# A change to a kernel

A Trainium2 kernel in raw Bass. Each change is traced through the code before it is run; then its result is given, and at the end why.

## The reference

~~~python
import numpy as np
import jax
import jax.numpy as jnp
def _softmax(x, axis=-1):
    return jax.nn.softmax(x, axis=axis)
def _gelu(x):
    return jax.nn.gelu(x, approximate=True)
def _silu(x):
    return jax.nn.silu(x)
def _sigmoid(x):
    return jax.nn.sigmoid(x)
def _layernorm(x, axis=-1, eps=1e-05):
    m = jnp.mean(x, axis=axis, keepdims=True)
    v = jnp.var(x, axis=axis, keepdims=True)
    return (x - m) / jnp.sqrt(v + eps)
def _scatter_add(tgt, idx, src, axis=0):
    return tgt.at[idx].add(src)
def _segment_sum(src, seg, n):
    return jax.ops.segment_sum(src, seg, n)
kernel_name = 'mk_prb_d1_jaxref_r8_1df775'
def setup_inputs(seed: int=0):
    np.random.seed(seed)
    _w = jnp.asarray
    def _L0_attn_setup():
        import jax, jax.numpy as jnp
        import numpy as np
        B, T, D, H = (4, 256, 128, 16)
        HD = D // H
        EPS = 1e-05
        NEG = 10000000000.0
        key = jax.random.key(seed)
        k1, k2, k3 = jax.random.split(key, 3)
        return {'target': jax.random.normal(k1, (B, T, D), dtype=jnp.float32), 'w_qkv': jax.random.normal(k2, (D, 3 * D), dtype=jnp.float32) * 0.02, 'w_proj': jax.random.normal(k3, (D, D), dtype=jnp.float32) * (0.02 / np.sqrt(24.0)), 'b_proj': jnp.zeros((D,), dtype=jnp.float32), 'ln_gamma': jnp.ones((D,), dtype=jnp.float32), 'ln_beta': jnp.zeros((D,), dtype=jnp.float32)}
    _L0_attn_in = _L0_attn_setup()
    def _L0_ffn_setup():
        import jax, jax.numpy as jnp
        import numpy as np
        E, D, MULT, K = (8, 128, 4, 2)
        B, S = (4, 256)
        H = MULT * D
        key = jax.random.key(seed)
        k0, k1, k2, k3 = jax.random.split(key, 4)
        x = jax.random.normal(k0, (B, S, D), dtype=jnp.float32)
        Wr = jax.random.normal(k1, (E, D), dtype=jnp.float32) * D ** (-0.5)
        W1 = jax.random.normal(k2, (E, D, H), dtype=jnp.float32) * D ** (-0.5)
        b1 = jnp.zeros((E, H), dtype=jnp.float32)
        W2 = jax.random.normal(k3, (E, H, D), dtype=jnp.float32) * H ** (-0.5)
        b2 = jnp.zeros((E, D), dtype=jnp.float32)
        return {'x': x, 'Wr': Wr, 'W1': W1, 'b1': b1, 'W2': W2, 'b2': b2}
    _L0_ffn_in = _L0_ffn_setup()
    _d = {'L0_attn_target': _L0_attn_in['target'], 'L0_attn_w_qkv': _L0_attn_in['w_qkv'], 'L0_attn_w_proj': _L0_attn_in['w_proj'], 'L0_attn_b_proj': _L0_attn_in['b_proj'], 'L0_attn_ln_gamma': _L0_attn_in['ln_gamma'], 'L0_attn_ln_beta': _L0_attn_in['ln_beta'], 'L0_ffn_Wr': _L0_ffn_in['Wr'], 'L0_ffn_W1': _L0_ffn_in['W1'], 'L0_ffn_b1': _L0_ffn_in['b1'], 'L0_ffn_W2': _L0_ffn_in['W2'], 'L0_ffn_b2': _L0_ffn_in['b2']}
    _x0 = _d['L0_attn_target']
    _d['L0_attn_target'] = jax.random.normal(jax.random.fold_in(jax.random.key(seed), 1), (32, 256, 128), dtype=_x0.dtype)
    del _x0
    return _d
def reference(L0_attn_target, L0_attn_w_qkv, L0_attn_w_proj, L0_attn_b_proj, L0_attn_ln_gamma, L0_attn_ln_beta, L0_ffn_Wr, L0_ffn_W1, L0_ffn_b1, L0_ffn_W2, L0_ffn_b2):
    def _L0_attn_ref(target, w_qkv, w_proj, b_proj, ln_gamma, ln_beta):
        import jax, jax.numpy as jnp
        import numpy as np
        B, T, D, H = (4, 256, 128, 16)
        HD = D // H
        EPS = 1e-05
        NEG = 10000000000.0
        b, t, d = target.shape
        resid = target
        qkv = target @ w_qkv
        q, k, v = jnp.split(qkv, 3, axis=-1)
        q = q.reshape(b, t, H, HD).transpose(0, 2, 1, 3)
        k = k.reshape(b, t, H, HD).transpose(0, 2, 1, 3)
        v = v.reshape(b, t, H, HD).transpose(0, 2, 1, 3)
        scores = jnp.einsum('bhqd,bhkd->bhqk', q, k) * (1.0 / np.sqrt(HD))
        causal = (jnp.arange(t)[:, None] >= jnp.arange(t)[None, :]).astype(scores.dtype)
        scores = scores * causal - (1.0 - causal) * NEG
        attn = jax.nn.softmax(scores, axis=-1)
        out = jnp.einsum('bhqk,bhkd->bhqd', attn, v)
        out = out.transpose(0, 2, 1, 3).reshape(b, t, d)
        proj = out @ w_proj + b_proj
        x = proj + resid
        mu = jnp.mean(x, axis=-1, keepdims=True)
        var = jnp.var(x, axis=-1, keepdims=True)
        return (x - mu) * jax.lax.rsqrt(var + EPS) * ln_gamma + ln_beta
    def _L0_ffn_ref(x, Wr, W1, b1, W2, b2):
        import jax, jax.numpy as jnp
        import numpy as np
        E, D, MULT, K = (8, 128, 4, 2)
        B, S = (4, 256)
        H = MULT * D
        probs = jax.nn.softmax(jnp.einsum('bsd,ed->bse', x, Wr), axis=-1)
        topv, topi = jax.lax.top_k(probs, K)
        combine = jnp.sum(topv[..., None] * jax.nn.one_hot(topi, E, dtype=x.dtype), axis=2)
        def body(acc, params):
            w1, bb1, w2, bb2, ce = params
            h = jax.nn.gelu(jnp.einsum('bsd,dh->bsh', x, w1) + bb1, approximate=False)
            y = jnp.einsum('bsh,hd->bsd', h, w2) + bb2
            return (acc + ce[..., None] * y, None)
        cE = jnp.moveaxis(combine, -1, 0)
        out, _ = jax.lax.scan(body, jnp.zeros_like(x), (W1, b1, W2, b2, cE))
        return out
    x = L0_attn_target
    xn = _layernorm(x, axis=-1)
    x = x + _L0_attn_ref(xn, L0_attn_w_qkv, L0_attn_w_proj, L0_attn_b_proj, L0_attn_ln_gamma, L0_attn_ln_beta) + _L0_ffn_ref(xn, L0_ffn_Wr, L0_ffn_W1, L0_ffn_b1, L0_ffn_W2, L0_ffn_b2)
    return x
_drawn_inputs = setup_inputs
def setup_inputs(seed=0):
    import zlib
    import numpy as np
    out = dict(_drawn_inputs(seed))
    spreads = {'L0_attn_b_proj': (0.0, 0.1),
     'L0_attn_ln_gamma': (1.0, 0.2),
     'L0_attn_ln_beta': (0.0, 0.1),
     'L0_ffn_b1': (0.0, 0.544),
     'L0_ffn_b2': (0.0, 0.371)}
    factors = {'L0_attn_w_qkv': 8.0, 'L0_attn_w_proj': 8.0}
    for name, (base, spread) in spreads.items():
        noise = np.random.default_rng([zlib.crc32(name.encode()), seed]).standard_normal(out[name].shape)
        drawn = base * np.exp(spread * noise) if base else spread * noise
        out[name] = jnp.asarray(drawn.astype(out[name].dtype))
    for name, factor in factors.items():
        out[name] = (out[name] * factor).astype(out[name].dtype)
    return out
~~~

## The kernel

This version passes the check below. Parts that the changes do not touch are left out, as marked.

~~~python
from contextlib import ExitStack
import concourse.bass as bass
from concourse import mybir
F32 = mybir.dt.float32
F16 = mybir.dt.float16
BF16 = mybir.dt.bfloat16
I32 = mybir.dt.int32
U32 = mybir.dt.uint32
ALU = mybir.AluOpType
ACT = mybir.ActivationFunctionType
AX = mybir.AxisListType
P = 128
def attention_and_moe(nc, x, w_qkv, w_proj, b_proj, gamma, beta, w_router, w1, b1, w2, b2, out):
    B, T, D = x.shape
    E, _, HID = w1.shape
    H = 16
    HD = D // H
    QT = T // P
    NT = B * QT
    HC = HID // P
    G, J = 4, 4
    ROWS = P // J
    SHIFT_ROW = 3
    LN_EPS = 1e-5
    SCALE = 1.0 / HD ** 0.5
    SHIFT_UNIT = 64.0
    MASKED = 32768.0
    S = 2 * P
    NS = B * T * 2 // S + E
    SW = D + 5
    NOWHERE = float(1 << 29)
    CHUNKS = 4
    TC = NT // CHUNKS
    assert D == P and QT == 2 and HD == 8 and G * J == H and ROWS == 4 * HD
    ctx = ExitStack()
    with ctx:
        def sb(name, shape, dt=F32):
            return ctx.enter_context(nc.sbuf_tensor(name, shape, dt))
        def sem(name):
            return ctx.enter_context(nc.semaphore(name))
        qk_rows = nc.dram_tensor("qk_rows", [2, 2, P, 4, T], F16).ap()
        parts_dram = nc.dram_tensor("parts_dram", [2 * B * T + NS * S, D], F32).ap()
        x_slots = nc.dram_tensor("x_slots", [NS * S, SW], F32).ap()
# ... lines 44 to 87 left out
        PIECES = E
# ... lines 89 to 106 left out
        BITS = (E - 1).bit_length()
        UNROLL = 8
        FIELDS = UNROLL + 2
        RUNS = NS // UNROLL + 1
# ... lines 111 to 130 left out
        Y_BUFS, DEST_BUFS = 4, 8
# ... lines 132 to 135 left out
        LAST_CHUNKS, PART_BUFS = 8, 4
        LC = NT // LAST_CHUNKS
        parts = xn_rows[:, :, :].rearrange("p t d -> p (t d)")[:, 0:NT * D].rearrange("p (b t d) -> p b t d", b=PART_BUFS, d=2 * D)
        wide = [ctx.enter_context(nc.psum_tensor(f"wide{i}", [P, 1024], F32)) for i in range(2)]
        logits = wide[0][:, 0:NT * E].rearrange("p (t e) -> p t e", e=E)
        bank = {n: ctx.enter_context(nc.psum_tensor(f"bank_{n}", [P, 512], F32)) for n in ("maxA", "maxB", "head", "misc")}
# ... lines 142 to 200 left out
        y_ready = sem("y_ready")
        placed = [sem(f"placed{u}") for u in range(DEST_BUFS)]
        parts_loaded = [sem(f"parts_loaded{u}") for u in range(PART_BUFS)]
        parts_added = sem("parts_added")
        out_ready = sem("out_ready")
        out_stored = sem("out_stored")
        PROJECT, MAXIMA, SOFT, FINISH, LAST = range(5)
        SEND = SOFT
        STAGES = 5
        USES = [
# ... lines 211 to 220 left out
        LAST_AFTER, SUM_AFTER, SEND_AFTER = "shift", "s0", ("m0", "s2")
        TAIL = 24
        assert (TAIL - STAGES + 1) % 2 == 0
        SCORES = [(0, (0,)), (0, (1,)), (1, (0, 1)), (0, (2,)), (0, (3,)), (1, (2, 3))]
        def has(s, stage):
            return 0 <= s - stage < B if isinstance(s, int) else True
        def use(s, what):
            name = next(n for n, w, _ in USES if w == what)
            mine = [(w, h) for n, w, h in USES if n == name]
            at = [w for w, h in mine if has(s, h)].index(what)
            per_stage = [(h, sum(x == h for _, x in mine)) for h in range(STAGES)]
            if isinstance(s, int):
                return name, at + sum(n * min(max(s - h, 0), B) for h, n in per_stage)
            return name, s * len(mine) + (at - sum(n * h for h, n in per_stage))
        def buf(name):
            return wide[int(name[-1])] if name.startswith("wide") else bank[name]
        def room(eng, s, what):
            name, before = use(s, what)
            if not isinstance(before, int) or before > 0:
                eng.wait_ge(emptied[name], before)
            return buf(name), filled[name]
        def full(eng, s, what):
            name, before = use(s, what)
            eng.wait_ge(filled[name], before + 1)
            return buf(name), emptied[name]
        def made(eng, s, what):
            name, before = use(s, what)
            eng.wait_ge(emptied[name], before + 1)
        def later(eng, sem_, count, when):
            if when:
                eng.wait_ge(sem_, count)
        def beyond(s, n):
            return s > n if isinstance(s, int) else True
        def steps(eng, step, after=((), ()), first_tile=None, written_out=False):
            experts = None
            first_whole = STAGES - 1 if not written_out else TAIL
            count = TAIL - first_whole
# ... lines 258 to 270 left out
        def experts_of(eng, i):
            return eng.value_load(packed_i[0:1, 0, bass.ds(i, 1)], min_val=0, max_val=(1 << FIELDS * BITS) - 1)
        def expert_of(experts, k, back):
            return (experts >> BITS * (k + 2 - back)) & (E - 1)
        def tiles(eng, step, load=True, experts=None, begun=0):
            for s in range(begun, UNROLL):
                step(s, s, experts)
            with eng.Fori(0, NS // UNROLL - 1) as i:
                experts = experts_of(eng, i + 1) if load else None
                for k in range(UNROLL):
                    step(i * UNROLL + (UNROLL + k), k, experts)
            experts = experts_of(eng, NS // UNROLL) if load else None
            step(NS, 0, experts)
            step(NS + 1, 1, experts)
        def first(s):
            return s < NS if isinstance(s, int) else True
        def hides(s):
            return 1 <= s <= NS if isinstance(s, int) else True
        def pieces(s):
            if not isinstance(s, int):
                return ()
            return [i for i in range(PIECES) if s == TAIL + i + (i == PIECES - 1)]
        def sends(s, what):
            if s < TAIL:
                places = SEND_AFTER
                begin = 2 * (s - SEND)
            else:
                places = ("m0", "s1", "s3") if (s - TAIL) % 2 == 0 else SEND_AFTER
                begin = 2 * (TAIL - SEND) + (5 * (s - TAIL) + 1) // 2
            return [t for u, t in enumerate(range(begin, begin + len(places))) if places[u] == what and 0 <= t < NT]
        def part_of(i, low):
            w, at = 2 * (2 * i // PIECES) + low, 2 * HID * (i % (PIECES // 2))
            return w_parts[:, w, at:at + 2 * HID]
        def second(s):
            return s >= 2 if isinstance(s, int) else True
        GROUPS = NT // 4
        ACT_GROUPS = 12
        ROUTER_SCALE = 64.0
        BETA_PARTS = 8
        ROUTE_PICKED = 11
        EXPERTS_PACKED = 16
        ROUTE_DONE = 38
        MOMENTS = [(0, 8), (8, 16), (16, 32), (32, 48), (48, 64)]
        assert NT == 64 and 4 * ACT_GROUPS == MOMENTS[-1][0]
        EARLY_AFTER = 4
        TRANSPOSED = ("maxA", "maxB", "head")
        def transposed(g):
            return bank[TRANSPOSED[g % 3]]
        def part_of_group(g, w):
            return xnT16[:, 2 * g:2 * g + 2, w, :]
        def wait_normed(eng, g):
            if g < ACT_GROUPS:
                eng.wait_ge(normed_act, g + 1)
            else:
                eng.wait_ge(normed_dve, g - ACT_GROUPS + 1)
        block = ctx.enter_context(nc.Block())
        @block.sync
        def _(sp):
# ... lines 329 to 332 left out
            def load_piece(i):
                w = w1[2 * i:2 * i + 2].rearrange("e p h -> p e h") if i < PIECES // 2 else \
                    w2[2 * i - PIECES:2 * i + 2 - PIECES].rearrange("e (c p) d -> p (e c) d", p=P)
                sp.dma_start(piece[i % 2].rearrange("p (a b) -> p a b", b=w.shape[2]), w).then_inc(piece_loaded[i % 2], 16)
            def fill_slots():
                sp.wait_ge(fill_ready, 1)
                xs = x_slots.rearrange("(c p r) d -> c p (r d)", c=16, p=P)
                for c in range(16):
                    sp.dma_start(xs[c, :, :], fill[:, :, :].rearrange("p r d -> p (r d)")).then_inc(slots_filled, 16)
                with nc.allow_non_contiguous_dma(reason="biases by hidden unit, once"):
                    sp.dma_start(b1_all[:, :, :], b1.rearrange("e (c p) -> p e c", p=P)).then_inc(expert_weights, 16)
                sp.dma_start(b2_twice[:, :, :], b2.rearrange("(o e) d -> o e d", o=1).to_broadcast([2, E, D])).then_inc(expert_weights, 16)
                for i in range(2):
                    load_piece(i)
            def load_half(b, par, h):
                gs = slice(2 * h, 2 * h + 2)
                qr = qk_rows[par, 0, :, :, :].rearrange("(g j d) t q -> j (d t) g q", g=G, j=J)
                kr = qk_rows[par, 1, :, :, :].rearrange("(g jd) t q -> (jd t) g q", g=G)
                for j in range(J):
                    rows = slice(ROWS * j, ROWS * (j + 1))
                    sp.dma_start(q_diag[rows, par, gs, j, :], qr[j, :, gs, :]).then_inc(half_loaded[h], 16)
                sp.dma_start(k_cat[:, par, gs, :], kr[:, gs, :]).then_inc(half_loaded[h], 16)
# ... lines 355 to 396 left out
            def tile(s, k, experts):
                quad = k % 4
                if not first(s):
                    return
                later(sp, xg_used, s * 2 - 6, beyond(s, 3))
                sp.nop(nofuse=True)
                sp.dma_start(xg[:, quad, :, :], x_slots[bass.ds(s * S, S), :].rearrange("(t p) d -> p t d", p=P)).then_inc(xg_loaded[quad], 16)
            tiles(sp, tile, load=False)
            for u in range(DEST_BUFS):
                sp.wait_ge(placed[u], 32 * (NS // DEST_BUFS))
            both = parts_dram[0:2 * B * T, :].rearrange("(t p c) d -> p t (c d)", p=P, c=2)
            for c in range(LAST_CHUNKS):
# ... lines 409 to 412 left out
        def _(pool):
# ... lines 414 to 432 left out
            pool.affine_select(out=mask16[:, :], in_=mask16[:, :], compare_op=ALU.is_ge, fill=-MASKED, base=0,
                               pattern=[[-1, P]], channel_multiplier=1).then_inc(consts, 1)
            pool.affine_select(out=after16[:, :], in_=after16[:, :], compare_op=ALU.is_gt, fill=-1.0, base=0,
                               pattern=[[1, P]], channel_multiplier=-1).then_inc(consts, 1)
            pool.iota(order[:, :], pattern=[[-1, E]], base=E, channel_multiplier=0,
                      allow_small_or_imprecise_dtypes=True).then_inc(consts, 1)
            pool.iota(tile_start[:, :], pattern=[[S, NS]], base=0, channel_multiplier=0,
                      allow_small_or_imprecise_dtypes=True).then_inc(consts, 1)
            pool.iota(xn_rows[:, :, D + 1], pattern=[[2 * P, NT]], base=0, channel_multiplier=2,
                      allow_small_or_imprecise_dtypes=True).then_inc(consts, 1)
            pool.memset(xn_rows[:, :, D + 3], 1.0).then_inc(consts, 1)
            pool.iota(minus_row[:, :], pattern=[[0, 1]], base=0, channel_multiplier=-1,
                      allow_small_or_imprecise_dtypes=True).then_inc(consts, 1)
            pool.iota(spare_row[:, :], pattern=[[P, NS * 2]], base=2 * B * T, channel_multiplier=1,
                      allow_small_or_imprecise_dtypes=True).then_inc(consts, 1)
            pool.memset(fill[:, :, :], 0.0).then_inc(consts, 1)
            pool.wait_ge(consts, 24)
            pool.memset(fill[:, :, D + 1], NOWHERE).then_inc(fill_ready, 1)
            pool.memset(q_diag[:, 0, :, :, :], 0.0).then_inc(consts, 1)
            for c, (begin, end) in enumerate(MOMENTS):
                pool.wait_ge(var_ready, c + 1)
                pool.tensor_tensor(rstd[:, begin:end], var[:, begin:end], half[:, 0:end - begin], ALU.pow).then_inc(rstd_ready, 1)
                if c == 1:
                    pool.wait_ge(w_high, 1)
                    pool.tensor_tensor(w16[:, 1, :], wqkv[:, :], w16[:, 0, :], ALU.subtract).then_inc(w_low, 1)
                    pool.memset(q_diag[:, 1, :, :, :], 0.0).then_inc(consts, 1)
                elif c == 2:
                    pool.memset(v_aug[:, :, :, :, :], 0.0).then_inc(consts, 1)
                    pool.wait_ge(consts, 27)
                    pool.memset(v_aug[:, :, :, :, HD:HD + 1], 1.0).then_inc(consts, 1)
            for c in range(BETA_PARTS):
                tiles_ = slice(NT // BETA_PARTS * c, NT // BETA_PARTS * (c + 1))
                wait_normed(pool, 2 * c + 1)
                pool.tensor_tensor(x_all[:, tiles_, :], x_all[:, tiles_, :],
                                   beta_bc[:, :].rearrange("p (o d) -> p o d", o=1).to_broadcast([P, NT // BETA_PARTS, D]), ALU.add).then_inc(offset_ready, 1)
            def send_tile(t):
                for c in range(2):
                    pool.indirect_dma_start(out=x_slots, out_offset=bass.IndirectOffsetOnAxis(ap=slot_i[:, t, c:c + 1], axis=0),
                                            in_=xn_rows[:, t, :], in_offset=None).then_inc(sent[t % 2], 16)
            def mask(s, u):
                made(pool, s, f"s{u}")
                pool.nop(nofuse=True)
                n, width = (J, T) if SCORES[u][0] == 0 else (2 * J, P)
                part = probs[:, u, :].rearrange("p (j q) -> p j q", q=width)[:, :, 0:P]
                pool.affine_select(out=part, in_=part, compare_op=ALU.is_ge, fill=0.0, base=0,
                                   pattern=[[0, n], [1, P]], channel_multiplier=-1).then_inc(probs_ready, 1)
            def sums(s):
                b = s - FINISH
                if has(s - 1, FINISH):
                    made(pool, s - 1, "proj")
                pool.tensor_tensor(xpb[:, :, :], xn_all[:, bass.ds(b * QT, QT), :],
                                   bproj_bc[:, :].rearrange("p (o d) -> p o d", o=1).to_broadcast([P, QT, D]), ALU.add).then_inc(xpb_ready, 1)
            def step(s, par):
                if isinstance(s, int) and s == SEND:
                    pool.wait_ge(slots_filled, 256)
                    pool.wait_ge(route, ROUTE_DONE)
                for _, what, stage_ in USES:
                    if what[0] == "s" and what != "shift" and has(s, SOFT):
                        mask(s, int(what[1:]))
                    for t in sends(s, what):
                        send_tile(t)
                    if what == SUM_AFTER and has(s, FINISH):
                        sums(s)
                if has(s, FINISH):
                    b = s - FINISH
                    pool.wait_ge(mv2_ready, b * 3 + 3)
                    pool.tensor_tensor(rstd2[:, :], mv2[:, :, 1], half[:, 0:QT], ALU.pow).then_inc(rstd2_ready, 1)
            steps(pool, step, written_out=True)
            def tile(s, k, experts):
                if second(s):
                    of = (k - 2) % DEST_BUFS
                    pool.wait_ge(y_ready, s * 2 - 2)
                    pool.nop(nofuse=True)
                    for t in range(2):
                        pool.indirect_dma_start(out=parts_dram, out_offset=bass.IndirectOffsetOnAxis(ap=dest[:, of, t:t + 1].bitcast(U32), axis=0),
                                                in_=y[:, of % Y_BUFS, t, :], in_offset=None).then_inc(placed[of], 16)
            tiles(pool, tile, load=False)
        @block.scalar
        def _(act):
            act.dma_start(wqkv[:, :], w_qkv).then_inc(weights_loaded, 16)
            act.dma_start(wp[:, :], w_proj).then_inc(weights_loaded, 16)
            act.dma_start(wr[:, :], w_router).then_inc(weights_loaded, 16)
            act.dma_start(bproj_bc[:, :], b_proj.rearrange("(o d) -> o d", o=1).to_broadcast([P, D])).then_inc(weights_loaded, 16)
            act.dma_start(gamma_bc[:, :], gamma.rearrange("(o d) -> o d", o=1).to_broadcast([P, D])).then_inc(weights_loaded, 16)
            act.dma_start(beta_bc[:, :], beta.rearrange("(o d) -> o d", o=1).to_broadcast([P, D])).then_inc(weights_loaded, 16)
            act.wait_ge(weights_loaded, 96)
            act.activation(w16[:, 0, :], wqkv[:, :], ACT.Copy).then_inc(w_high, 1)
            act.wait_ge(wrT_filled, 1)
            act.activation(wr16[:, 0, :], bank["head"][:, 0:E], ACT.Copy, scale=ROUTER_SCALE).then_inc(wr_high, 1)
            def high_group(g):
                act.wait_ge(xnT_filled, g + 1)
                act.activation(part_of_group(g, 0), transposed(g)[:, :].rearrange("p (b q) -> p b q", b=2), ACT.Copy).then_inc(x_high, 1)
            def exp_of_logits():
                act.wait_ge(less_top, 2)
                act.activation(prob[:, :, :], prob[:, :, :], ACT.Exp, scale=1.0 / ROUTER_SCALE).then_inc(exp_router, 1)
                act.activation(top[:, 1, :], top[:, 1, :], ACT.Exp, scale=1.0 / ROUTER_SCALE).then_inc(exp_router, 1)
            def copy(s, what, dst, cols, rows=P, scale=1.0):
                ps, empty = full(act, s, what)
                act.activation(dst, ps[0:rows, 0:cols], ACT.Copy, scale=scale).then_inc(empty, 1)
            def exp(s, u):
                ps, empty = full(act, s, f"s{u}")
                act.activation(probs[:, u, :], ps[:, :], ACT.Exp, scale=SCALE).then_inc(empty, 1)
            def step(s, par):
                for _, what, stage_ in USES:
                    if not has(s, stage_):
                        pass
                    elif what == "qk":
                        ps, _ = full(act, s, what)
                        later(act, rows_stored, s * 16, beyond(s, 0))
                        act.activation(split[:, 0:5:4, :], ps[:, :].rearrange("p (c q) -> p c q", c=2), ACT.Copy).then_inc(qk_hi_ready, 1)
                    elif what == "v":
                        ps, empty = full(act, s, what)
                        act.activation(v_aug[:, 1 - par, :, :, 0:HD],
                                       ps[:, 0:QT * D].rearrange("p (t h d) -> p t h d", t=QT, h=H), ACT.Copy).then_inc(empty, 1)
                    elif what in ("o0", "o1"):
                        ps, empty = full(act, s, what)
                        half_ = int(what[1:])
                        act.activation(o_T[:, 2 * half_:2 * half_ + 2, :], ps[:, :], ACT.Copy).then_inc(empty, 1)
                    elif what == "onT":
                        copy(s, what, o_nT[:, :], T)
                    elif what == "shift":
                        copy(s, what, shift_T[:, :], T, rows=H, scale=1.0 / SHIFT_UNIT)
                    elif what[0] == "s":
                        exp(s, int(what[1:]))
                for i in pieces(s):
                    act.wait_ge(piece_loaded[i % 2], 16 * (i // 2 + 1))
                    act.activation(part_of(i, 0), piece[i % 2], ACT.Copy).then_inc(piece_high, 1)
            def hidden(s, par, e, half_):
                act.wait_ge(h_filled, s * 2 + (half_ + 1))
                for c in range(HC // 2 * half_, HC // 2 * (half_ + 1)):
                    act.activation(hT[:, par, c, :], wide[par][:, S * c:S * (c + 1)], ACT.Gelu,
                                   bias=b1_all[:, bass.ds(e, 1), c:c + 1].rearrange("p a b -> p (a b)")).then_inc(h_ready, 1)
            def high_hidden(s, par, half_):
                cs = slice(HC // 2 * half_, HC // 2 * (half_ + 1))
                act.wait_ge(h_ready, s * HC + HC // 2 * (half_ + 1))
                act.activation(hT_parts[:, par, 0, cs, :], hT[:, par, cs, :], ACT.Copy).then_inc(h_high, 1)
            def tile(s, k, experts):
                quad = k % 4
                par = quad % 2
                if hides(s):
                    hidden(s - 1, 1 - par, expert_of(experts, k, 1), 0)
                if first(s):
                    act.wait_ge(xg_T_filled, s + 1)
                    act.activation(xgT[:, par, 0, :], bank[("maxA", "misc")[par]][:, 0:S], ACT.Copy).then_inc(xg_T_high, 1)
                if hides(s):
                    high_hidden(s - 1, 1 - par, 0)
                    hidden(s - 1, 1 - par, expert_of(experts, k, 1), 1)
                if second(s):
                    of = (k - 2) % DEST_BUFS
                    before = (k - 2 - Y_BUFS) % DEST_BUFS
                    later(act, placed[before], (s - k) * 4 + (32 if k >= 2 + Y_BUFS else 0), beyond(s, 1 + Y_BUFS))
                    act.wait_ge(xg_used, s * 2 - 2)
                    act.wait_ge(y_filled, s - 1)
                    for t in range(2):
                        act.activation(y[:, of % Y_BUFS, t, :], bank[("head", "maxB")[par]][:, D * t:D * (t + 1)], ACT.Copy,
                                       scale=chosen[:, of, t, 0:1]).then_inc(y_ready, 1)
            def first_tile():
                act.wait_ge(expert_weights, 32)
                act.wait_ge(packing, EXPERTS_PACKED)
                experts = experts_of(act, 0)
                tile(0, 0, experts)
                return experts
# ... lines 595 to 614 left out
        def _(dve):
            V = nc.vector
            dve.wait_ge(consts, 23)
            V.tensor_reduce(is_edge[:, :], head_edge[:, :], axis=AX.X, op=ALU.max).then_inc(prep, 1)
            dve.wait_ge(prep, 1)
            V.tensor_scalar(split[:, 7, :], split[:, 7, :], is_edge[:, :], SHIFT_UNIT, ALU.add, ALU.mult).then_inc(prep, 1)
            def normalise_group(g):
                for t in range(4 * g, 4 * g + 4):
                    ins = V.tensor_scalar(xn_all[:, t, :], x_all[:, t, :], mean[:, t:t + 1], rstd[:, t:t + 1], ALU.subtract, ALU.mult)
                ins.then_inc(normed_dve, 1)
            def low_group(g):
                dve.wait_ge(x_high, g + 1)
                V.tensor_tensor(part_of_group(g, 1), transposed(g)[:, :].rearrange("p (b q) -> p b q", b=2), part_of_group(g, 0),
                                ALU.subtract).then_inc(x_low, 1)
            def low_router():
                dve.wait_ge(wr_high, 1)
                V.scalar_tensor_tensor(out=wr16[:, 1, :], in0=bank["head"][:, 0:E], scalar=ROUTER_SCALE, in1=wr16[:, 0, :],
                                       op0=ALU.mult, op1=ALU.subtract).then_inc(wr_low, 1)
            def tiles_moments(begin, end):
                for t in range(begin, end):
                    if t % 8 == 0:
                        dve.wait_ge(x_loaded[t // 8], 16)
                    V.bn_stats(stats[:, t, :], x_all[:, t, :]).then_inc(prep, 1)
            prep_count = 2
            def moments(c):
# ... lines 640 to 645 left out
                V.tensor_tensor(dev[:, cols], me, mo, ALU.subtract).then_inc(prep, 1)
                V.tensor_tensor(var[:, cols], se, so, ALU.add).then_inc(prep, 1)
                V.tensor_tensor(mean[:, cols], me, mo, ALU.add).then_inc(prep, 1)
                dve.wait_ge(prep, prep_count + 1)
                V.tensor_tensor(dev[:, cols], dev[:, cols], dev[:, cols], ALU.mult).then_inc(prep, 1)
                dve.wait_ge(prep, prep_count + 4)
                V.scalar_tensor_tensor(out=var[:, cols], in0=dev[:, cols], scalar=D / 4.0, in1=var[:, cols],
                                       op0=ALU.mult, op1=ALU.add).then_inc(prep, 1)
                dve.wait_ge(prep, prep_count + 5)
                V.scalar_tensor_tensor(out=var[:, cols], in0=var[:, cols], scalar=1.0 / D, in1=eps[:, 0:end - begin],
                                       op0=ALU.mult, op1=ALU.add).then_inc(var_ready, 1)
                prep_count += 5
            def offsets(c):
                cols = slice(*MOMENTS[c])
                dve.wait_ge(rstd_ready, c + 1)
                V.scalar_tensor_tensor(out=offset[:, cols], in0=mean[:, cols], scalar=-0.5, in1=rstd[:, cols],
                                       op0=ALU.mult, op1=ALU.mult).then_inc(moments_ready, 1)
            route_count = 0
            def then(ins):
                nonlocal route_count
                route_count += 1
                ins.then_inc(route, 1)
                dve.wait_ge(route, route_count)
            def over_experts(a):
                return a.rearrange("p (t o) -> p t o", o=1).to_broadcast([P, NT, E])
            def over_tiles(a, n_):
                return a.rearrange("p (o e) -> p o e", o=1).to_broadcast([P, n_, E])
            def picks():
# ... lines 674 to 676 left out
                for c in range(2):
                    of = (logits, others)[c]
                    then(V.tensor_reduce(top[:, c, :], of[:, :, :], axis=AX.X, op=ALU.max))
                    then(V.tensor_tensor(is_top16[:, :, :], of[:, :, :], over_experts(top[:, c, :]), ALU.is_equal))
                    then(V.tensor_tensor(key16[:, :, :], is_top16[:, :, :], over_tiles(order16[:, :], NT), ALU.mult))
                    then(V.tensor_reduce(best[:, c, :], key16[:, :, :], axis=AX.X, op=ALU.max))
                    then(V.tensor_tensor(pick16[:, c, :, :], over_tiles(order16[:, :], NT), over_experts(best[:, c, :]), ALU.is_equal))
                    if c == 0:
                        then(V.scalar_tensor_tensor(out=others[:, :, :].rearrange("p t e -> p (t e)"),
                                                    in0=pick16[:, 0, :, :].rearrange("p t e -> p (t e)"), scalar=-FAR,
                                                    in1=wide[0][:, 0:NT * E], op0=ALU.mult, op1=ALU.add))
                assert route_count == ROUTE_PICKED + 1, route_count
            def places():
                nonlocal route_count
                V.tensor_tensor(prob[:, :, :], logits[:, :, :], over_experts(top[:, 0, :]), ALU.subtract).then_inc(less_top, 1)
                V.tensor_tensor(top[:, 1, :], top[:, 1, :], top[:, 0, :], ALU.subtract).then_inc(less_top, 1)
                then(V.tensor_scalar(xn_rows[:, :, D + 4], best[:, 0, :], -1.0, float(E), ALU.mult, ALU.add))
                dve.wait_ge(route_counts, 1)
                total = wide[1][:, 512:1024]
                then(V.tensor_reduce(padded[:, :], total.rearrange("p (t e) -> p e t", e=E), axis=AX.X, op=ALU.add))
                then(V.tensor_scalar(padded_i[:, :], padded[:, :], float(S - 1), None, ALU.add))
                then(V.tensor_scalar(padded_i[:, :], padded_i[:, :], S.bit_length() - 1, None, ALU.logical_shift_right))
                then(V.tensor_scalar(padded[:, :], padded_i[:, :], float(S), None, ALU.mult))
                then(V.tensor_tensor_scan(ends[:, :], ones[:, 0:E], padded[:, :], 0.0, ALU.mult, ALU.add))
                then(V.tensor_tensor(padded[:, :], ends[:, :], padded[:, :], ALU.subtract))
                for e in range(E):
                    V.tensor_tensor_scan(place[:, :, e], ones[:, :], total.rearrange("p (t e) -> p t e", e=E)[:, :, e],
                                         padded[:, e:e + 1], ALU.mult, ALU.add).then_inc(route, 1)
                    route_count += 1
                dve.wait_ge(exp_router, 2)
                then(V.tensor_reduce(red[:, :], prob[:, :, :], axis=AX.X, op=ALU.add))
                then(V.tensor_tensor(rank[:, :, :], wide[1][:, 0:512].rearrange("p (t e) -> p t e", e=E), place[:, :, :], ALU.add))
                for c in range(2):
                    V.tensor_tensor((others, place)[c][:, :, :], pick16[:, c, :, :], rank[:, :, :], ALU.mult).then_inc(route, 1)
# ... lines 711 to 714 left out
                for c in range(2):
                    V.tensor_reduce(slot[:, c, :], (others, place)[c][:, :, :], axis=AX.X, op=ALU.add).then_inc(route, 1)
                    route_count += 1
                for c in range(2):
# ... lines 719 to 722 left out
            def then_pack(ins):
                nonlocal packing_count
                packing_count += 1
                ins.then_inc(packing, 1)
                dve.wait_ge(packing, packing_count)
            def pack_experts():
                dve.wait_ge(slots_filled, 256)
                then_pack(V.tensor_tensor(past[:, :, :], tile_start[:, :].rearrange("p (t o) -> p t o", o=1).to_broadcast([P, NS, E]),
                                     over_tiles(ends[:, :], NS), ALU.is_ge))
                then_pack(V.tensor_reduce(expert[:, :], past[:, :, :], axis=AX.X, op=ALU.add))
                then_pack(V.tensor_scalar(padded_experts[:, 2:2 + NS], expert[:, :], float(E - 1), None, ALU.min))
                for j in range(FIELDS):
                    u, place = divmod(j, FIELDS // 2)
# ... lines 736 to 738 left out
                    else:
                        then_pack(V.scalar_tensor_tensor(out=packed[:, u, :], in0=field, scalar=float(1 << BITS * place), in1=packed[:, u, :],
                                                    op0=ALU.mult, op1=ALU.add))
                then_pack(V.tensor_copy(packed_i[:, :, :], packed[:, :, :]))
                then_pack(V.tensor_scalar(packed_i[:, 1, :], packed_i[:, 1, :], BITS * FIELDS // 2, None, ALU.logical_shift_left))
                then_pack(V.tensor_tensor(packed_i[:, 0, :], packed_i[:, 0, :], packed_i[:, 1, :], ALU.bitwise_or))
                assert packing_count == EXPERTS_PACKED, packing_count
            FAR = 1e38
            def maximum(s, m):
                ps, empty = full(dve, s, f"m{m}")
                g, u = divmod(m, 3)
                if u == 0:
                    dst, nh = shift[:, 0, :, g], 4
                else:
                    dst, nh = shift[:, 1, 2 * (u - 1):2 * u, g], 2
                V.tensor_reduce(dst, ps[:, :].rearrange("p (j k) -> p j k", j=nh), axis=AX.X, op=ALU.max,
                                negate=True).then_inc(empty, 1)
            def normalise(s, t):
                ps, empty = full(dve, s, f"oT{t}")
                heads = ps[:, :].rearrange("p (h r) -> p h r", r=ROWS)
                V.reciprocal(rden[:, :], heads[:, :, HD]).then_inc(rden_ready, 1)
                dve.wait_ge(rden_ready, (s - FINISH) * 2 + (t + 1))
                V.tensor_tensor(o_n[:, t, :, :], heads[:, :, 0:HD],
                                rden[:, :].rearrange("p (h o) -> p h o", o=1).to_broadcast([P, H, HD]), ALU.mult).then_inc(empty, 1)
            def low_parts(s):
                ps, empty = full(dve, s, "qk")
                dve.wait_ge(qk_hi_ready, s + 1)
                V.tensor_tensor(split[:, 2:6:3, :], ps[:, :].rearrange("p (c q) -> p c q", c=2),
                                split[:, 0:5:4, :], ALU.subtract).then_inc(empty, 1)
                V.tensor_copy(split[:, 1:7:5, :], split[:, 0:5:4, :]).then_inc(qk_high_ready, 1)
            def add_and_measure(s):
                b = s - FINISH
                ps, empty = full(dve, s, "proj")
                dve.wait_ge(xpb_ready, b * 1 + 1)
                V.tensor_tensor(x2[:, :, :], ps[:, 0:QT * D].rearrange("p (t d) -> p t d", t=QT), xpb[:, :, :], ALU.add).then_inc(empty, 1)
                made(dve, s, "proj")
                for t in range(QT):
# ... lines 776 to 780 left out
                dve.wait_ge(mv2_ready, b * 3 + 2)
                V.tensor_scalar(mv2[:, :, 1], mv2[:, :, 1], LN_EPS, None, ALU.add).then_inc(mv2_ready, 1)
            def last(s):
                b = s - LAST
                for t in range(QT):
                    V.scalar_tensor_tensor(out=y2[:, t, :], in0=x2[:, t, :], scalar=mv2[:, t, 0:1], in1=gamma_bc[:, :],
                                           op0=ALU.subtract, op1=ALU.mult).then_inc(y2_ready, 1)
                dve.wait_ge(rstd2_ready, b * 1 + 1)
                for t in range(QT):
                    dve.wait_ge(y2_ready, b * 2 + (t + 1))
                    mine = x_all[:, bass.ds(b * QT + t, 1), :].rearrange("p a d -> p (a d)")
                    V.scalar_tensor_tensor(out=mine, in0=y2[:, t, :], scalar=rstd2[:, t:t + 1], in1=mine,
                                           op0=ALU.mult, op1=ALU.add).then_inc(res_ready, 1)
            def step(s, par):
                for _, what, stage_ in USES:
# ... lines 796 to 813 left out
            def low_piece(i):
                dve.wait_ge(piece_high, i + 1)
                V.tensor_tensor(part_of(i, 1), piece[i % 2], part_of(i, 0), ALU.subtract).then_inc(piece_low, 1)
            def split_b2():
                dve.wait_ge(rows_stored, 16 * B)
                dve.wait_ge(expert_weights, 32)
                V.memset(b2_parts[:, :, :], 0.0).then_inc(b2_ready, 1)
                V.tensor_copy(b2_high[0:2, :, :], b2_twice[:, :, :]).then_inc(b2_ready, 1)
                dve.wait_ge(b2_ready, 2)
                V.scalar_tensor_tensor(out=b2_parts[0:2, :, :], in0=b2_high[0:2, :, :], scalar=minus_row[:, :], in1=b2_twice[:, :, :],
                                       op0=ALU.mult, op1=ALU.add).then_inc(b2_ready, 1)
            def low_hidden(s, par, half_):
                cs = slice(HC // 2 * half_, HC // 2 * (half_ + 1))
                if half_ == 0:
                    dve.wait_ge(h_high, s + 1)
                else:
                    dve.wait_ge(h_ready, s * HC + HC)
                    V.tensor_copy(hT_parts[:, par, 0, cs, :], hT[:, par, cs, :]).then_inc(h_high_2, 1)
                    dve.wait_ge(h_high_2, s + 1)
                V.tensor_tensor(hT_parts[:, par, 1, cs, :], hT[:, par, cs, :], hT_parts[:, par, 0, cs, :],
                                ALU.subtract).then_inc(h_parts_ready, 1)
            def tile(s, k, experts):
                quad = k % 4
                par = quad % 2
                if first(s):
# ... lines 839 to 842 left out
                    dve.wait_ge(choosing, s + 1)
                    V.tensor_tensor(chosen[:, k, :, :], chosen[:, k, :, :], xg[:, quad, :, D:D + 2], ALU.add).then_inc(xg_used, 1)
                    dve.wait_ge(xg_T_high, s + 1)
                    V.tensor_tensor(xgT[:, par, 1, :], bank[("maxA", "misc")[par]][:, 0:S], xgT[:, par, 0, :], ALU.subtract).then_inc(xg_T_ready, 1)
                    later(dve, placed[k], (s - k) * 4, beyond(s, DEST_BUFS - 1))
                    dve.wait_ge(xg_used, s * 2 + 1)
                    V.tensor_tensor(dest[:, k, :], chosen[:, k, :, 1], spare_row[:, bass.ds(s * 2, 2)], ALU.min).then_inc(xg_used, 1)
# ... lines 850 to 878 left out
            cols = slice(*MOMENTS[4])
            V.tensor_scalar(mean[:, cols], mean[:, cols], 0.5, None, ALU.mult).then_inc(prep, 1)
            prep_count += 1
            dve.wait_ge(prep, prep_count)
# ... lines 883 to 888 left out
            dve.wait_ge(offset_ready, BETA_PARTS)
            steps(dve, step, after=((), (places,)), first_tile=lambda: tile(0, 0, None))
            tiles(dve, tile, load=False, begun=1)
            for c in range(LAST_CHUNKS):
                mine = parts[:, c % PART_BUFS, :, :]
                here = x_all[:, LC * c:LC * (c + 1), :]
                dve.wait_ge(parts_loaded[c % PART_BUFS], 16 * (c // PART_BUFS + 1))
                V.tensor_tensor(mine[:, :, 0:D], mine[:, :, 0:D], mine[:, :, D:2 * D], ALU.add).then_inc(parts_added, 1)
                dve.wait_ge(parts_added, c + 1)
                V.tensor_tensor(here, here, mine[:, :, 0:D], ALU.add).then_inc(out_ready, 1)
        @block.tensor
        def _(pe):
            M = nc.tensor.matmul
# ... lines 902 to 904 left out
            PRODUCTS = ((0, 0), (0, 1), (1, 0))
            def router(g):
                pe.wait_ge(x_low, g + 1)
                for t in range(4 * g, 4 * g + 4):
                    for n_, (xp, wp_) in enumerate(PRODUCTS):
                        last = M(logits[:, t, :], xnT16[:, t // 2, xp, P * (t % 2):P * (t % 2 + 1)], wr16[:, wp_, :],
                                 start=(n_ == 0), stop=(n_ == 2), skip_group_check=True)
                if g == GROUPS - 1:
                    last.then_inc(logits_filled, 1)
            def count_picks():
                pe.wait_ge(route, ROUTE_PICKED + 1)
                for n_, counting in enumerate((after16, ones16)):
                    for c in range(2):
                        last = M(wide[1][:, 512 * n_:512 * (n_ + 1)], counting[:, :], pick16[:, c, :, :].rearrange("p t e -> p (t e)"),
                                 start=(c == 0), stop=(c == 1))
                last.then_inc(route_counts, 1)
            def step(s, par):
# ... lines 922 to 935 left out
                def maxima(m):
                    ps, fill_ = room(pe, s, f"m{m}")
                    g, u = divmod(m, 3)
                    qt, js, keys = (0, range(J), P) if u == 0 else (1, (2 * u - 2, 2 * u - 1), T)
                    for n_, j in enumerate(js):
                        M(ps[:, keys * n_:keys * (n_ + 1)], q_diag[:, 1 - par, g, j, P * qt:P * (qt + 1)],
                          k_cat[:, 1 - par, g, 0:keys], start=(n_ == 0), stop=False, skip_group_check=True)
                    nh = len(js)
                    dst = ps[:, :].rearrange("p (j k) -> p j k", j=nh)[:, :, keys - P:keys]
                    M(dst, ident16[:, :], mask16[:, :].rearrange("p (o k) -> p o k", o=1).to_broadcast([P, nh, P]),
                      start=False, stop=True, skip_group_check=True).then_inc(fill_, 1)
                def values(half_, of, count):
                    ps, fill_ = room(pe, s, f"o{half_}")
                    first_ = 3 * half_
                    pe.wait_ge(probs_ready, count)
                    for n_ in range(2):
                        g = 2 * half_ + n_
                        for kt in range(QT):
                            for j in range(J):
                                if kt == 0:
                                    p_, dst = probs[:, first_ + n_, T * j:T * (j + 1)], ps[32 * j:32 * (j + 1), T * n_:T * (n_ + 1)]
                                else:
                                    at = 512 * n_ + P * j
                                    p_, dst = probs[:, first_ + 2, at:at + P], ps[32 * j:32 * (j + 1), T * n_ + P:T * (n_ + 1)]
                                last = M(dst, v_aug[:, of, kt, J * g + j, :], p_, start=(kt == 0), stop=(kt == 1),
                                         skip_group_check=True)
                    last.then_inc(fill_, 1)
                def project_qk():
                    ps, fill_ = room(pe, s, "qk")
                    for c in range(2):
                        for n_, (wp_, xp) in enumerate(PRODUCTS):
                            last = M(ps[:, T * c:T * (c + 1)], w16[:, wp_, D * c:D * (c + 1)],
                                     xnT16[:, bass.ds(s, 1), xp, :].rearrange("p a q -> p (a q)"), start=(n_ == 0), stop=(n_ == 2))
                    last.then_inc(fill_, 1)
                def project_v():
                    ps, fill_ = room(pe, s, "v")
                    for t in range(QT):
                        for n_, (xp, wp_) in enumerate(PRODUCTS):
                            last = M(ps[:, D * t:D * (t + 1)], xnT16[:, bass.ds(s - 1, 1), xp, P * t:P * (t + 1)].rearrange("p a q -> p (a q)"),
                                     w16[:, wp_, 2 * D:3 * D], start=(n_ == 0), stop=(n_ == 2))
                    last.then_inc(fill_, 1)
                def transpose_sums(t):
                    ps, fill_ = room(pe, s, f"oT{t}")
                    if t == 0:
                        made(pe, s, "o1")
                    for g in range(G):
                        last = nc.tensor.transpose(ps[:, P * g:P * (g + 1)], o_T[:, g, P * t:P * (t + 1)], ident[:, :])
                    last.then_inc(fill_, 1)
                def transpose_shifts():
                    made(pe, s, "m10")
                    made(pe, s, "m11")
                    ps, fill_ = room(pe, s, "shift")
                    for t in range(QT):
                        last = nc.tensor.transpose(ps[0:H, P * t:P * (t + 1)],
                                                   shift[:, t, :, :].rearrange("p j g -> p (j g)"), ident[:, :])
                    last.then_inc(fill_, 1)
                def transpose_normed():
                    made(pe, s, "oT1")
                    ps, fill_ = room(pe, s, "onT")
                    for t in range(QT):
                        last = nc.tensor.transpose(ps[:, P * t:P * (t + 1)], o_n[:, t, :, :].rearrange("p h d -> p (h d)"), ident[:, :])
                    last.then_inc(fill_, 1)
                def project_out():
                    made(pe, s, "onT")
                    ps, fill_ = room(pe, s, "proj")
                    for t in range(QT):
                        last = M(ps[:, D * t:D * (t + 1)], o_nT[:, P * t:P * (t + 1)], wp[:, :], start=True, stop=True)
                    last.then_inc(fill_, 1)
# ... lines 1004 to 1026 left out
            def all_emptied(names):
                for name in names:
                    pe.wait_ge(emptied[name], B * sum(n == name for n, _, _ in USES))
            def tile(s, k, experts):
# ... lines 1031 to 1039 left out
                if second(s):
                    later(pe, y_ready, s * 2 - 6, beyond(s, 3))
                    results = bank[("head", "maxB")[par]]
                    for t in range(2):
                        M(results[:, D * t:D * (t + 1)], one_rows[:, :], b2_parts[:, bass.ds(e_2, 1), :].rearrange("p a d -> p (a d)"),
                          start=(t == 0), stop=False, skip_group_check=True)
                    for c in range(HC):
                        if c % 2 == 0:
                            pe.wait_ge(h_parts_ready, s * 2 + (c // 2 - 3))
                        for t in range(2):
                            for n_, (hp, wp_) in enumerate(PRODUCTS):
                                last = M(results[:, D * t:D * (t + 1)], hT_parts[:, par, hp, c, P * t:P * (t + 1)],
                                         w2_parts[:, wp_, bass.ds(e_2, 1), c, :].rearrange("p a d -> p (a d)"),
                                         start=False, stop=(c == HC - 1 and n_ == 2), skip_group_check=True)
                    last.then_inc(y_filled, 1)
                if first(s):
# ... lines 1056 to 1062 left out
            def first_tile():
                all_emptied(("maxA", "wide0"))
                pe.wait_ge(piece_low, PIECES)
                pe.wait_ge(b2_ready, 3)
                pe.wait_ge(packing, EXPERTS_PACKED)
                experts = experts_of(pe, 0)
                tile(0, 0, experts)
                return experts
# ... lines 1071 to 1090 left out
_INS = {
# ... lines 1092 to 1095 left out
def kernel(**inputs):
    import numpy as np
    from concourse import bacc
    from concourse.bass_utils import run_bass_kernel_spmd
    nc = bacc.Bacc("TRN2", target_bir_lowering=False, num_devices=1)
    arrays, args = {}, {}
    for name, short in _INS.items():
        a = np.ascontiguousarray(inputs[name])
        arrays[f"in_{short}"] = a
        args[short] = nc.dram_tensor(f"in_{short}", a.shape, mybir.dt.from_np(a.dtype), kind="ExternalInput").ap()
    out = nc.dram_tensor("out_0", inputs["L0_attn_target"].shape, F32, kind="ExternalOutput").ap()
# ... lines 1107 to 1110 left out
~~~

## The check

Each version is built for the chip and then run in the instruction-level simulator with its race detector on. The run must end, and the outputs must be finite and agree with the reference within bounds. A version can fail by a data race, a semaphore race, a deadlock, NaN or inf, wrong values, a read of memory that it has not written, or a refusal by the build. The simulator fills memory that was never written with NaN and refuses most reads of bytes that still belong to an earlier tile.

## Change 1, to the kernel above

~~~diff
--- before.py
+++ after.py
@@ -505,7 +505,7 @@
                     pool.nop(nofuse=True)
                     for t in range(2):
                         pool.indirect_dma_start(out=parts_dram, out_offset=bass.IndirectOffsetOnAxis(ap=dest[:, of, t:t + 1].bitcast(U32), axis=0),
-                                                in_=y[:, of % Y_BUFS, t, :], in_offset=None).then_inc(placed[of], 16)
+                                                in_=y[:, of % Y_BUFS, t, :], in_offset=None, bounds_check=2 * B * T - 1, oob_is_err=False).then_inc(placed[of], 16)
             tiles(pool, tile, load=False)
         @block.scalar
         def _(act):
~~~

### Trace

1. The one hunk is in Pool's `tile`. The scatter `pool.indirect_dma_start(out=parts_dram, ...)` gains `bounds_check=2 * B * T - 1, oob_is_err=False`. It touches `parts_dram`, the indices `dest[:, of, t:t + 1]`, the source `y[:, of % Y_BUFS, t, :]` and the semaphores `placed[0..7]`. No instruction is added or removed.

2. Numbers. B = 32 and T = 256, so 2·B·T = 16384 and the bound is 16383. S = 256 and NS = 16384 / 256 + 8 = 72. `parts_dram` has 16384 + 72·256 = 34816 rows.

3. Which indices reach the scatter? DVE writes `dest[:, k, :]` as min(`chosen[:, k, :, 1]`, `spare_row[:, ds(s*2, 2)]`).
- The `spare_row` iota has base 16384, step 128 and channel multiplier 1, so column j, partition p holds 16384 + 128j + p.
- Tile 0 gets 16384..16639, tile 36 gets 25600..25855, and tile 71 gets 34560..34815.
- `chosen[..., 1]` receives `xg[:, quad, :, D+1]` plus a term set in left-out lines.
- For a real token, column D+1 comes from the iota `[[2 * P, NT]]` with multiplier 2, which gives 256t + 2p, at most 16382.
- For an empty slot it is `NOWHERE` = 2^29 from `fill`, so the minimum picks the spare row, which is at least 16384.
The lines that form the added term (839 to 842) are left out.

4. Does the bound cut off a real row? The reader is `both = parts_dram[0:2 * B * T, :]`, viewed as `(t p c) d` with c = 2. A token therefore owns rows 256t + 2p + c, and the last is 63·256 + 254 + 1 = 16383, which equals the bound.
If the bound is the largest allowed index, row 16383 is written. If it were exclusive, row 16383 would stay unwritten and be read in the last chunk. The Trainium skill does not say which reading holds. The value size − 1 is the form of an inclusive limit, and under it rows 0..16383 all pass.

5. Does anyone read the rows that are now dropped? Rows 16384..34815 were written only as a dump for padding slots. The printed read is limited to `[0:2 * B * T]`. With 16384 real picks in 18432 slots, 2048 rows are skipped and none of them lies in `both`. The load lines 409 to 412 are left out, but the view they draw on ends at row 16383.

6. Uniqueness of indices. The Trainium skill, in "DMA: Bandwidth & Descriptors", requires destination indices to be unique within one scatter. Real rows are one per token and pick. Dropping the spare rows can only remove writes, so no duplicate arises.

7. Do the `placed` counts still add up? Pool's step s ≥ 2 uses `of = (k - 2) % 8` and issues two DMAs of 16 each.
- s = 2 raises `placed[0]` to 32, and s = 10 raises it to 64.
- s = 72 (k = 0) uses `placed[6]` and s = 73 (k = 1) uses `placed[7]`.
- Steps 2..73 make 72 tiles, 9 per semaphore, so each ends at 288. SP waits for `32 * (72 // 8)` = 288.
- DVE at s = 8, k = 0 waits `placed[0]` ≥ 32. ACT at s = 6 has `before` = 0 and waits 0 + 32. Both match.
These waits and increments are textually unchanged.

8. Can a scatter with every row skipped fail to increment? Padded expert counts sum to between 64 and 72 tiles, so trailing tiles, and whole halves of partly filled tiles, can be entirely out of bounds. The same DMA page states that a Pool-issued DMA has all 16 engines post their +1 whatever the transfer shape. The Trainium skill does not describe skipped rows as such. The increment is attached to the DMA through `.then_inc(placed[of], 16)`, and `oob_is_err=False` asks for a skip instead of an abort. This gives no certain hang.

9. Ordering and legality. The indirect DMA remains on GpSimd, with an SBUF source, a DRAM destination and U32 indices. Pool's `wait_ge(y_ready, s * 2 - 2)` still precedes the reads of `y`. `dest` is covered through ACT's `wait_ge(xg_used, s * 2 - 2)` ahead of the `y_ready` increments. Reuse of `y` and `dest` is guarded by the `placed` waits of step 7. The bound is a Python integer constant, used in straight code and in the `Fori` body. How the builder holds it across 20 or more call sites is not printed, so a register or argument refusal remains possible but is not shown.

10. Weighing. No certain fault was found. The riskiest access is the read of row 16383 and its neighbours through `both`. It is closed by `bounds_check=2 * B * T - 1` admitting 0..16383 and by `sp.wait_ge(placed[u], 288)`. The remaining risks are a builder refusal of the constant bound, and then a lost increment on fully skipped DMAs. The forecast is a pass.

Verdict before the run: it passes the check (chance of passing: 80 in 100).

### Result

The version passed the check.

## Why change 1 passed

A near version produced NaN or inf:

~~~text
NonfiniteError: parts_dram has 262144 nan elements, 100%
~~~

From that version to this one:

~~~diff
--- before.py
+++ after.py
@@ -506,5 +506,5 @@
                     for t in range(2):
                         pool.indirect_dma_start(out=parts_dram, out_offset=bass.IndirectOffsetOnAxis(ap=dest[:, of, t:t + 1].bitcast(U32), axis=0),
-                                                in_=y[:, of % Y_BUFS, t, :], in_offset=None, bounds_check=2 * B * T - 1, oob_is_err=False, compute_op=ALU.add).then_inc(placed[of], 16)
+                                                in_=y[:, of % Y_BUFS, t, :], in_offset=None, bounds_check=2 * B * T - 1, oob_is_err=False).then_inc(placed[of], 16)
             tiles(pool, tile, load=False)
         @block.scalar
~~~

The change holds because the bound splits `parts_dram` where its reader stops. `both = parts_dram[0:2 * B * T, :]` covers rows 0..16383. Token rows are 256t + 2p + c, at most 16383, and `bounds_check=2 * B * T - 1` admits them. Padding slots carry `NOWHERE`, so `ALU.min` with `spare_row` gives an index of 16384 or more, and those rows are skipped.

No printed line clears `parts_dram`, so each read row must be overwritten by its scatter. The scatter as a plain copy, with no `compute_op`, does that, ahead of `sp.wait_ge(placed[u], 32 * (NS // DEST_BUFS))`.

The near version added `compute_op=ALU.add`. The Trainium skill ("DMA: Bandwidth & Descriptors") states that an accumulating DMA reads its destination and writes it later. The simulator fills unwritten memory with NaN, so the sums are NaN. The message names `parts_dram` with 262144 elements, 100%. That equals 8 · 128 · 256, one `LC`-tile chunk of `both`, so it is likely the first chunk load.

On a chip the add would likely land on stale HBM bytes (not run). Whether fully skipped scatters still post their 16 on a chip is also not run.

The trace in hindsight. Steps 4, 5 and 7 decided it: the bound 16383 equals the last row of `both`, the 2048 skipped rows lie beyond it, and each `placed` ends at 288.

Step 3 rested on the left-out lines that form the added term, and step 5 on the left-out chunk loads. Step 4 inferred an inclusive bound from its form.

The pass settles three doubts for the build and simulator: the constant bound is accepted, row 16383 is written, and scatters with skipped rows still reach the awaited counts. The trace never noted that `parts_dram` is uncleared and relies on overwriting, which is where the near version broke.

To carry over. When a scatter gains a bounds check, compare the bound with the highest real index and with the range its reader loads. When it gains an accumulate op, find who writes the destination rows before the first add.
